# A change to a kernel

A Trainium2 kernel in raw Bass. Each change is traced through the code before it is run; then its result is given, and at the end why.

## The inputs

From the reference program:

~~~python
kernel_name = 'mk_seq_postln_d4_jaxref_r8_6eb67b'
~~~

The reference program's inputs, by name, type and shape:

~~~text
L0_attn_x: float32 [16, 256, 128]
L0_attn_Wq: float32 [128, 128]
L0_attn_bq: float32 [128]
L0_attn_Wk: float32 [128, 128]
L0_attn_bk: float32 [128]
L0_attn_Wv: float32 [128, 128]
L0_attn_bv: float32 [128]
L0_attn_Wo: float32 [128, 128]
L0_attn_bo: float32 [128]
L0_ffn_router_w: float32 [128, 8]
L0_ffn_w1: float32 [8, 128, 512]
L0_ffn_b1: float32 [8, 512]
L0_ffn_w2: float32 [8, 512, 128]
L0_ffn_b2: float32 [8, 128]
L1_attn_W: float32 [384, 128]
L1_attn_b: float32 [384]
L1_ffn_W_r: float32 [128, 128]
L1_ffn_W_k: float32 [128, 128]
L1_ffn_W_v: float32 [128, 128]
L1_ffn_mu_r: float32 [128]
L1_ffn_mu_k: float32 [128]
L2_attn_Wq: float32 [128, 128]
L2_attn_Wk: float32 [128, 128]
L2_attn_Wv: float32 [128, 128]
L2_attn_Wo: float32 [128, 128]
L2_ffn_W_r: float32 [128, 128]
L2_ffn_W_k: float32 [128, 128]
L2_ffn_W_v: float32 [128, 128]
L2_ffn_mu_r: float32 [128]
L2_ffn_mu_k: float32 [128]
L3_attn_W_q: float32 [128, 64]
L3_attn_W_k: float32 [128, 64]
L3_attn_W_v: float32 [128, 64]
L3_attn_W_o: float32 [64, 128]
L3_ffn_gate_w: float32 [16, 128]
L3_ffn_w1: float32 [16, 128, 512]
L3_ffn_w2: float32 [16, 512, 128]
~~~

## The kernel

This version passes the check below. Parts that the changes do not touch are left out, as marked.

~~~python
from contextlib import ExitStack
import numpy as np
import concourse.bass as bass
from concourse import mybir
P = 128
D = 128
SEQS = 16
S = 256
TILES = SEQS * S // P
HEADS = 16
DH = D // HEADS
SLOTS = 4
# ... lines 13 to 19 left out
E3 = 16
# ... lines 21 to 33 left out
COLS = ["bq0", "bk0", "bq1", "bk1", "mr1", "mk1", "mr2", "mk2"]
ROWS = ["bv0", "bo0", "bv1"]
class Seq:
    def __init__(self, n, slot, least, turn):
        self.n, self.slot, self.least, self.turn = n, slot, least, turn
    def back(self, k):
        return self.n - (k if isinstance(self.n, int) else min(k, self.least))
def sweep(eng, lags, step, n=SEQS, lead=0):
    def peeled(s):
        step(lambda k: Seq(s - k, (s - k) % SLOTS, s - k, (s - k) // SLOTS) if 0 <= s - k < n else None)
    first = lags - 1 + lead
    full = n - first
    for s in range(first):
        peeled(s)
    with eng.Fori(0, full // SLOTS) as i:
        for c in range(SLOTS):
            s0 = first + c
            step(lambda k: Seq(SLOTS * i + (s0 - k), (s0 - k) % SLOTS, s0 - k,
                               i + (s0 - k) // SLOTS))
    for s in range(first + full // SLOTS * SLOTS, n + lags - 1):
        peeled(s)
# ... lines 55 to 58 left out
        self.res, self.res_sb = slots("res", [P, 2, D]), sem("res_sb" + name)
        self.st, self.ln_st = slots("st", [P, 2, 6]), sem("ln_st" + name)
# ... lines 61 to 63 left out
        self.ln_x = sem("ln_x" + name)
def behind(at, k):
    return lambda i: at(i + k)
def wait(eng, sem, n):
    if isinstance(n, int) and n <= 0:
        return
    eng.wait_ge(sem, n)
# ... lines 71 to 73 left out
def post_norm_stack(nc, x, mats, cols, rows, router0, pack0,
                    w_l3, wo_l3, gate, pack3, out):
    with ExitStack() as ctx:
        def sb(name, shape, dt=F32, at=ctx):
            return at.enter_context(nc.sbuf_tensor(name, shape, dt))
        def sem(name):
            return ctx.enter_context(nc.semaphore(name))
        xg = sb("xg", [P, TILES, D])
        wm = sb("wm", [P, len(MATS), D])
        cv = sb("cv", [P, len(COLS)])
# ... lines 84 to 86 left out
        row1 = sb("row1", [1, len(ROWS) * D])
        rowb = sb("rowb", [P, len(ROWS), D])
        ident = sb("ident", [P, P])
# ... lines 90 to 93 left out
        hide_k = sb("hide_k", [P, 2, P], BF16)
# ... lines 95 to 100 stand in the diff
        every = Norm(sb, sem, "")
        mixed = Norm(sb, sem, "_m")
        res, res_sb, ln_x = every.res, every.res_sb, every.ln_x
        zero_col = sb("zero_col", [P, 1])
        xr = [sb(f"xr{i}", [P, 2, 2, RW]) for i in range(SLOTS)]
        xrt = [sb(f"xrt{i}", [P, S]) for i in range(2)]
        EM = max(E0, E3)
        NG = GROUPS0 + 1
        LD = 64
        rw0 = sb("rw0", [P, E0])
        rw3 = sb("rw3", [P, E3])
        wl = sb("wl", [P, 3, LD])
        wo = sb("wo", [P, D])
# ... lines 114 to 120 left out
        zt = sb("zt", [P, CAP3 * RW // P])
# ... lines 122 to 127 stand in the diff
        topi = [sb(f"topi{i}", [P, 2, 8], U32) for i in range(2)]
# ... lines 129 to 139 left out
        sm = [sb(f"sm{i}", [P, 4, 2]) for i in range(2)]
# ... lines 141 to 149 stand in the diff
            mt = [sb(f"mt{i}", [6 * HP, S], BF16, mem) for i in range(2)]
            ob = sb("ob", [P, 4, S], F32, mem)
            rc = [sb(f"rc{i}", [P, 2, HEADS], F32, mem) for i in range(2)]
# ... lines 153 to 158 stand in the diff
        p0 = psum("p0", [P, 512])
        p1 = psum("p1", [P, 512])
# ... lines 161 to 165 left out
        consts_v = sem("consts_v")
        w_in = sem("w_in")
        x_first = sem("x_first")
        x_in = sem("x_in")
# ... lines 170 to 174 left out
        xt_sb = sem("xt_sb")
# ... lines 176 to 189 left out
        stack_zero = sem("stack_zero")
# ... lines 191 to 197 left out
        ont_ps = sem("ont_ps")
# ... lines 199 to 205 stand in the diff
        rows_moved = [sem(f"rows_moved{i}") for i in range(SLOTS)]
        xrt_ps, xrt_sb = sem("xrt_ps"), sem("xrt_sb")
        SPLITS = 16 * (2 * len(PAIRS) + 1)
        def mat(name):
            return wm[:, MATS.index(name), :]
        def col(name):
            return cv[:, COLS.index(name):COLS.index(name) + 1]
        def row(name):
# ... lines 214 to 226 left out
        def transpose_x(pe, q, done):
            pe.wait_ge(x_loaded[q.slot], 16 * (done // SLOTS + q.turn + 1))
            pe.transpose(p0[:, 0:P], xs[q.slot][:, 0, :], ident[:, :])
            pe.transpose(p0[:, P:S], xs[q.slot][:, 1, :], ident[:, :]).then_inc(xt_ps, 1)
# ... lines 231 to 241 stand in the diff
        def norm_rstd(pool, q, done, of=None):
            of = of or every
            wait_apart(pool, of.ln_mv, 2 * (done + q.n + 1), passed)
            nc.gpsimd.tensor_scalar(of.ve[q.slot][:, :, :], of.mv[q.slot][:, :, 1:2], EPS, None,
                                    ALU.add).then_inc(of.ln_ve, 1)
# ... lines 247 to 258 stand in the diff
        T0 = 4
        V0 = T0 + 1
        assert (V0 + 4) % 8 == 1
        def heads_sync(sp, a, g, n, routed):
            def step(at):
                if (q := at(0)):
                    load_x(sp, q, g, n)
                if (q := at(4)):
                    sp.wait_ge(mt_sb, a + q.n + 1)
                    for of_pair in range(2):
                        r = HALF * of_pair + MAX_AT
                        sp.dma_start(qs[q.slot][r:r + 2 * DH + 1:DH, :, :],
                                     mt[q.slot % 2][3 * HP * of_pair:3 * HP * (of_pair + 1), :]).then_inc(mrows[q.slot], 16)
# ... lines 272 to 278 stand in the diff
                    for part in range(3):
                        wait_apart(sp, parts_sb, 3 * (a + q.n) + part + 1, passed)
                        for r, of in enumerate(PAIRS):
                            for i, stack in enumerate((qs, ks)):
# ... lines 283 to 292 left out
        def by_half(dst, left, right, first=True):
# ... lines 294 to 297 left out
        def heads_tensor(pe, a, g, causal, layer, routed):
# ... lines 299 to 372 left out
            def between(at, j, u):
# ... lines 374 to 377 left out
                if j == 1 and (q := at(0)):
                    xq = xt[q.slot][:, 1:1 + S]
# ... lines 380 to 468 left out
            def step(at):
                for j in range(8):
                    for u in range(2):
                        scores(at(3) if j >= T0 else at(4), (j - T0) % 8, at(2) if j >= M0 else at(3), (j - M0) % 8, u)
                        between(at, j, u)
                    if (q := at(3) if j >= V0 else at(4)):
                        times_v(q, (j - V0) % 8)
# ... lines 476 to 530 left out
        def heads_vector(dve, a, n, causal, layer, routed):
# ... lines 532 to 556 left out
            def step(at):
                for j in range(8):
# ... lines 559 to 606 left out
                    if routed:
                        if j >= 5 and (q := at(6)):
                            choose(dve, q, 0, E0, 2, p1[:, 0:2 * E0], j - 5)
                        if j < 3 and (q := at(7)):
                            choose(dve, q, 0, E0, 2, p1[:, 0:2 * E0], j + 3)
                        if j >= 2 and j != 4 and (q := at(7)):
                            put(dve, q, 0, E0, 2, base0, p0[:, S:S + 2 * E0], j - 2 if j < 4 else j - 3)
                        if j < 2 and (q := at(8)):
# ... lines 615 to 621 stand in the diff
                    wait_apart(pool, place_sb, q.n + 1, passed)
                    number(pool, q, 0, xr[q.slot][:, :, :, D:D + 1])
                    scatter(pool, q, 0, xr[q.slot][:, 0], xs0)
                if layer == 0 and (q := at(3)):
# ... lines 626 to 638 left out
        pt0, pt1, pm0, pm1, po0, po1 = (b[:, i, :] for b in (pt, pm, po) for i in range(2))
        with ExitStack() as mem:
            kq = [sb(f"kq{i}", [P, 2, S], F32, mem) for i in range(2)]
            v1 = [sb(f"v1_{i}", [P, 2, D], F32, mem) for i in range(2)]
            vn = [sb(f"vn{i}", [P, 2, D], F32, mem) for i in range(2)]
            e1 = [sb(f"e1_{i}", [P, 2, S], F32, mem) for i in range(2)]
            m1 = [sb(f"m1_{i}", [P, 2], F32, mem) for i in range(2)]
# ... lines 646 to 669 stand in the diff
                    wait(pe, e1_sb, 2 * q.back(1))
                    for t in range(2):
                        last = pe.matmul((pt1, pm1)[s][:, t * S:t * S + S], kq[s][:, 1, t * P:t * P + P], kq[s][:, 0, :],
                                         start=True, stop=True)
                    last.then_inc(s1_ps, 1)
                if (q := at(0)):
                    pe.wait_ge(xt_sb, g + q.n + 1)
                    wait(pe, kq_sb, 2 * q.n)
                    xq = xt[q.slot][:, 1:1 + S]
                    pe.matmul(p1[:, 0:S], mat("q1"), xq, start=True, stop=True)
                    pe.matmul(p1[:, S:2 * S], mat("k1"), xq, start=True, stop=True).then_inc(kq_ps, 1)
                    wait(pe, v1_sb, q.n)
                    for t in range(2):
                        last = pe.matmul(pt0[:, t * P:t * P + P], xq[:, t * P:t * P + P], mat("v1"),
# ... lines 684 to 698 stand in the diff
                                             accum_out=sum1[s][:, t:t + 1]).then_inc(e1_sb, 1)
                if (q := at(0)):
                    act.wait_ge(kq_ps, q.n + 1)
                    wait(act, s1_ps, q.back(1))
# ... lines 703 to 705 left out
            sweep(act, 6, step)
        def single_vector(dve, n):
            def step(at):
                at = behind(at, 1)
# ... lines 710 to 721 stand in the diff
                    nc.vector.tensor_reduce(m1[s][:, :], (pt1, pm1)[s][:, :].rearrange("p (t k) -> p t k", t=2), AX.X,
                                            ALU.max).then_inc(s1_nb, 1)
                    dve.wait_ge(s1_nb, 2 * q.n + 1)
                    nc.vector.tensor_scalar(nb1[s][:, :], m1[s][:, :], -1.0 / D, None,
                                            ALU.mult).then_inc(s1_nb, 1)
                if (q := at(0)):
                    s = q.slot % 2
                    dve.wait_ge(v1_ps, q.n + 1)
                    wait(dve, vn_sb, 2 * (q.back(1)))
# ... lines 731 to 770 stand in the diff
                    for t in range(2):
# ... lines 772 to 807 stand in the diff
                    s = q.slot % 2
                    dve.wait_ge(vf_ps, a + q.n + 1)
                    nc.vector.tensor_tensor(gv[s][:, :, :], pt1[:, 0:S].rearrange("p (t d) -> p t d", t=2),
                                            rs[q.slot][:, :, :], ALU.mult).then_inc(gv_sb, 1)
                    dve.wait_ge(gv_sb, a + q.n + 1)
# ... lines 813 to 836 stand in the diff
            zq = [sb(f"zq{i}", [P, 2, LD], F32, mem) for i in range(2)]
            den = [sb(f"den{i}", [P, 2], F32, mem) for i in range(2)]
            den2 = [sb(f"den2_{i}", [P, 2], F32, mem) for i in range(2)]
            inv3 = [sb(f"inv3_{i}", [P, 2], F32, mem) for i in range(SLOTS)]
            o3 = [sb(f"o3_{i}", [P, 2, LD], F32, mem) for i in range(2)]
            ot3 = [sb(f"ot3_{i}", [P, P], F32, mem) for i in range(2)]
            xt3 = [sb(f"xt3_{i}", [P, S], F32, mem) for i in range(2)]
        t3_ps, tok_ps, low_sb, el_sb, qt3_sb, vt3_sb, tok_sb = (sem(s) for s in (
            "t3_ps", "tok_ps", "low_sb", "el_sb", "qt3_sb", "vt3_sb", "tok_sb"))
        a3_ps, z3_ps, am_sb, zq_sb, den_sb = (sem(s) for s in ("a3_ps", "z3_ps", "am_sb", "zq_sb", "den_sb"))
        o3_ps, o3_sb, ot3_ps, ot3_sb, y3_ps = (sem(s) for s in ("o3_ps", "o3_sb", "ot3_ps", "ot3_sb", "y3_ps"))
        def linear_sync(sp, g, n):
            def step(at):
                if (q := at(0)):
                    load_x(sp, q, g, n)
                if (q := at(6)):
                    wait_apart(sp, ln_x, 2 * (n + q.n + 1), passed)
                    sp.dma_start(xg[:, bass.ds(2 * q.n, 2), :], rows3[q.slot][:, :, 0:D]).then_inc(rows_moved[q.slot], 16)
            sweep(sp, 7, step)
        def linear_tensor(pe, g, n, a):
            logits, ranks = pm0[:, S:S + 2 * E3], pm1[:, S:S + 2 * E3]
            def step(far):
# ... lines 859 to 865 stand in the diff
                    pe.wait_ge(am_sb, 2 * (q.n + 1))
                    wait(pe, o3_sb, q.n)
                    if far(6):
                        pe.wait_ge(xrt_sb, a + far(6).n + 1)
                    k0, k1 = tok[q.slot][:, 0, 1, :], tok[q.slot][:, 1, 1, :]
# ... lines 871 to 887 stand in the diff
                        pe.wait_ge(lg_sb, a + far(6).n + 1)
                    k0, k1 = tok[q.slot][:, 0, 1, :], tok[q.slot][:, 1, 1, :]
# ... lines 890 to 895 stand in the diff
                    wait(pe, res_sb, n + q.n)
                    pe.transpose(po1[:, 0:P], o3[q.slot % 2][:, :, :].rearrange("p t d -> p (t d)"),
                                 ident[:, :]).then_inc(ot3_ps, 1)
                if (q := far(5)):
# ... lines 900 to 902 left out
                    wait(pe, xrt_sb, a + q.n)
                    pe.transpose(po0[:, S:S + P], rows3[q.slot][:, 0, 0:D], ident[:, :])
                    pe.transpose(po0[:, S + P:2 * S], rows3[q.slot][:, 1, 0:D], ident[:, :]).then_inc(xrt_ps, 1)
                if (q := at(0)):
# ... lines 907 to 920 stand in the diff
                    wait(pe, res_sb, n + q.n)
                    if far(7):
                        pe.wait_ge(rank_sb, a + far(7).n + 1)
# ... lines 924 to 928 left out
                if (q := far(5)):
                    pe.wait_ge(xrt_sb, a + q.n + 1)
                    if at(1):
                        pe.wait_ge(zq_sb, at(1).n + 1)
                    wait(pe, lg_sb, a + q.n)
                    for t in range(2):
                        last = pe.matmul(logits[:, t * E3:t * E3 + E3], xt3[q.slot % 2][:, t * P:t * P + P], rw3[:, :],
                                         start=True, stop=True)
                    last.then_inc(lg_ps, 1)
            sweep(pe, 8, step)
        def linear_scalar(act, g, a):
            def step(far):
                at = behind(far, 1)
# ... lines 942 to 945 left out
                if (q := at(2)):
                    act.wait_ge(ot3_ps, q.n + 1)
                    wait(act, y3_ps, q.back(1))
                    nc.scalar.copy(ot3[q.slot % 2][:, :], po1[:, 0:P]).then_inc(ot3_sb, 1)
                if (q := far(5)):
                    act.wait_ge(xrt_ps, a + q.n + 1)
                    wait(act, lg_ps, a + q.back(1))
                    nc.scalar.copy(xt3[q.slot % 2][:, :], po0[:, S:2 * S]).then_inc(xrt_sb, 1)
                if (q := at(0)):
# ... lines 955 to 968 stand in the diff
        def linear_vector(dve, n, a):
            logits, ranks = pm0[:, S:S + 2 * E3], pm1[:, S:S + 2 * E3]
            def step(far):
# ... lines 972 to 1009 left out
# ... lines 1010 to 1016 stand in the diff
                    dve.wait_ge(el_sb, 2 * q.n + 2)
                    nc.vector.scalar_tensor_tensor(tok[q.slot][:, :, :, :].rearrange("p a b c -> p (a b c)"),
                                                   pt0[:, 0:S], 0.0, el[s][:, :], ALU.max, ALU.add).then_inc(tok_sb, 1)
# ... lines 1020 to 1036 left out
            def step(at):
                if (q := at(8)):
                    wait_apart(pool, place_sb, a + q.n + 1, passed)
                    number(pool, q, a, rows3[q.slot][:, :, D:D + 1])
                    scatter(pool, q, 0, rows3[q.slot], xs3)
                if (q := at(3)):
                    norm_rstd(pool, q, n)
            sweep(pool, 9, step)
        def load_x_only(sp, lags, g, n):
            def step(at):
                if (q := at(0)):
                    load_x(sp, q, g, n)
# ... lines 1049 to 1178 left out
        def ranks_tensor(pe, q, a, E, bank):
            pe.wait_ge(sel_sb, a + q.n + 1)
            pe.wait_ge(seen_sb, a // SEQS + a + q.n + 1)
            wait(pe, rank_sb, a + q.n)
            s, before = sel[q.slot], seen[q.slot][:, 0:E]
            pe.matmul(bank[:, 0:E], upto16[:, :], s[:, 0, 0:E], start=True, stop=False)
            pe.matmul(bank[:, 0:E], ones16[:, :], before, start=False, stop=True)
            pe.matmul(bank[:, E:2 * E], upto16[:, :], s[:, 1, 0:E], start=True, stop=False)
            pe.matmul(bank[:, E:2 * E], ones16[:, :], s[:, 0, 0:E], start=False, stop=False)
            pe.matmul(bank[:, E:2 * E], ones16[:, :], before, start=False, stop=True).then_inc(rank_ps, 1)
# ... lines 1189 to 1289 left out
            def step(at):
                if (q := at(1)) and (first or not (isinstance(q.n, int) and q.n < SLOTS)):
                    e = sp.value_load(g_exp[0:1, bass.ds(q.n, 1)], min_val=0, max_val=E0 - 1) if first else q.n
                    wait_apart(sp, yt_sb, a + q.back(3), passed)
                    load_weights(q.slot, e)
                if (q := at(0)):
                    if first:
                        r = sp.value_load(g_off[0:1, bass.ds(q.n, 1)], min_val=0, max_val=E0 * ROOM0 + 7 * S)
                    else:
                        r = q.n * CAP3
                    wait_apart(sp, to_row_sb, a + q.back(3), passed)
                    sp.dma_start(xe[q.slot][:, 0:2, :], rows_in[bass.ds(r, 2 * P), :].rearrange("(t p) d -> p t d", p=P)
                                 ).then_inc(rows_in_sb[q.slot], 16)
                    if not first:
                        sp.dma_start(xe[q.slot][0:T - 2 * P, 2, :], rows_in[bass.ds(r + 2 * P, T - 2 * P), :]
                                     ).then_inc(rows_in_sb[q.slot], 16)
# ... lines 1306 to 1338 left out
            def step(at):
                if (q := at(1)):
                    wait(act, yt_ps, a + q.back(1))
                    for c in range(FC):
                        act.wait_ge(he_ps, 4 * (a + q.n) + c + 1)
                        nc.scalar.activation(he[q.slot % 2][:, c, 0:T], hb[c][:, 0:T], ACT.Gelu_apprx_tanh,
                                             bias=we[q.slot][:, B1_AT + c:B1_AT + c + 1] if biased else zero_col[:, :]
                                             ).then_inc(he_sb, 1)
            sweep(act, 4, step, n)
        def experts_vector(dve, a, T, n, biased):
# ... lines 1349 to 1351 left out
            def step(at):
# ... lines 1353 to 1369 left out
                if (q := at(3)):
                    dve.wait_ge(ye_ps, a + q.n + 1)
                    wait(dve, grp_out[q.slot], outs + 16 * k * q.turn)
                    for i, j, m in whole:
                        last = nc.vector.tensor_copy(ye[q.slot][0:m, i:j, :],
# ... lines 1375 to 1383 stand in the diff
        OUTS3 = 16 * 3 * E3 // SLOTS
        def experts_pool(pool, a, T, n, rows):
            if a:
                pool.wait_ge(zeroed, 48)
            def step(at):
                if (q := at(3)):
                    pool.wait_ge(to_row_sb, a + q.n + 1)
                    wait_apart(pool, ye_sb, a + q.n + 1, passed)
                    for i, m in pieces(T):
                        pool.indirect_dma_start(
                            out=rows, out_offset=bass.IndirectOffsetOnAxis(ap=to_row[q.slot][0:m, i:i + 1], axis=0),
                            in_=ye[q.slot][0:m, i, :], in_offset=None).then_inc(grp_out[q.slot], 16)
# ... lines 1396 to 1399 left out
            def step(at):
                if (q := at(0)):
                    wait_apart(sp, mixed.res_sb, a + q.back(3), passed)
                    for c in range(choices):
                        sp.dma_start(yr[q.slot][:, :, c, :],
                                     rows[bass.ds(SPARE + c * SEQS * S + q.n * S, S), :].rearrange("(t p) d -> p t d", p=P)
                                     ).then_inc(gathered[q.slot], 16)
                then(at)
            sweep(sp, lags, step)
        def combine_pool(pool, a, then=None):
            def step(at):
                if then:
                    then(behind(at, 6))
                if (q := at(3)):
                    norm_rstd(pool, q, a, mixed)
# ... lines 1415 to 1457 left out
        N = SEQS
        CONSTS_V = 3 * SLOTS + 3 + SLOTS + 3
        block = ctx.enter_context(nc.Block())
        @block.sync
# ... lines 1462 to 1475 stand in the diff
                         zt[:, 0:2 * RW].unsqueeze(1).to_broadcast([P, 8, 2 * RW])).then_inc(zeroed, 16)
# ... lines 1477 to 1490 left out
        def _(pe):
# ... lines 1492 to 1495 left out
            by_half(po1[:, 0:2], ident[:, :], cv[:, 0:2]).then_inc(rows_ps, 1)
            pe.wait_ge(rows_sb, SPREAD)
            heads_tensor(pe, 0, 0, False, 0, True)
# ... lines 1499 to 1514 stand in the diff
            linear_scalar(act, 5 * N, N)
            experts_scalar(act, NG, CAP3, E3, False)
        @block.vector
        def _(dve):
# ... lines 1519 to 1536 left out
            nc.vector.tensor_scalar(omu[:, :], cv[:, COLS.index("mr1"):COLS.index("mr1") + 4], -1.0, 1.0,
                                    ALU.mult, ALU.add).then_inc(consts_v, 1)
# ... lines 1539 to 1546 left out
            dve.wait_ge(x_in, 16)
            count_from_zero()
            heads_vector(dve, 0, 0, False, 0, True)
# ... lines 1550 to 1558 stand in the diff
            experts_vector(dve, NG, CAP3, E3, False)
            for s in rows_moved:
                dve.wait_ge(s, 48 * (N // SLOTS))
            combine_vector(dve, N, 1, 32 * N)
        @block.gpsimd
        def _(pool):
# ... lines 1565 to 1604 left out
            pool.wait_ge(consts, CONSTS + 2 * SLOTS + 1)
# ... lines 1606 to 1614 stand in the diff
_INS = ["x", "mats", "cols", "rows", "router0", "pack0", "w_l3", "wo_l3", "gate", "pack3"]
def kernel(**inputs):
# ... lines 1617 to 1636 left out
    cols = [col_by_dim(a["L0_attn_bq"]), col_by_dim(a["L0_attn_bk"]), b1[0:D], b1[D:2 * D],
# ... lines 1638 to 1662 left out
~~~

## The check

Each version is built for the chip and then run in the instruction-level simulator with its race detector on. The run must end, and the outputs must be finite and agree with the reference within bounds. A version can fail by a data race, a semaphore race, a deadlock, NaN or inf, wrong values, a read of memory that it has not written, or a refusal by the build. The simulator fills memory that was never written with NaN and refuses most reads of bytes that still belong to an earlier tile.

## Change 1, to the kernel above

~~~diff
--- before.py
+++ after.py
@@ -95,6 +95,7 @@
         hide_q = sb("hide_q", [P, 2, P], BF16)
         half = sb("half", [P, 2])
         omu = sb("omu", [P, 4])
+        w_before = sb("w_before", [P, 4, D])
         xs = [sb(f"xs{i}", [P, 2, D]) for i in range(SLOTS)]
         rows3 = [sb(f"rows3_{i}", [P, 2, RW]) for i in range(SLOTS)]
         xt = [sb(f"xt{i}", [P, 1 + S]) for i in range(SLOTS)]
@@ -122,6 +123,7 @@
         spare = sb("spare", [P, SLOTS, 4])
         HALF, HP, MAX_AT = P // 2, HEADS // 2, 6
         ks = [sb(f"ks{i}", [P, HP, S], BF16) for i in range(SLOTS)]
+        qs = [sb(f"qs{i}", [P, HP, S], BF16) for i in range(SLOTS)]
         va = [sb(f"va{i}", [P, 2, HEADS, 32]) for i in range(SLOTS)]
         lg = [sb(f"lg{i}", [P, 2, EM]) for i in range(2)]
         top = [sb(f"top{i}", [P, 2, 8]) for i in range(2)]
@@ -141,9 +143,7 @@
         gs = [sb(f"gs{i}", [P, 2, EM]) for i in range(2)]
         run = [sb(f"run{i}", [P, EM]) for i in range(2)]
         with ExitStack() as mem:
-            qs = [sb(f"qs{i}", [P, HP, S], BF16, mem) for i in range(SLOTS)]
             ex = [sb(f"ex{i}", [P, 4, S], F32, mem) for i in range(2)]
-            parts = [sb(f"parts{i}", [P, 3, 2, S], BF16, mem) for i in range(2)]
             mx = [sb(f"mx{i}", [P, 2, 2, HP], F32, mem) for i in range(2)]
             mr = [sb(f"mr{i}", [P, 2, 2, HP], F32, mem) for i in range(2)]
             mp = [sb(f"mp{i}", [P, 2, 2, 3, HP], BF16, mem) for i in range(2)]
@@ -153,6 +153,7 @@
             on = [sb(f"on{i}", [P, 2, D], F32, mem) for i in range(2)]
             ont = [sb(f"ont{i}", [P, S], F32, mem) for i in range(2)]
             xb = [sb(f"xb{i}", [P, 2, D], F32, mem) for i in range(SLOTS)]
+            parts = [sb(f"parts{i}", [P, 3, 2, S], BF16, mem) for i in range(2)]
         PAIRS = [(0, 0), (1, 0), (2, 0), (0, 1), (1, 1), (0, 2)]
         def psum(name, shape, dt=F32):
             return ctx.enter_context(nc.psum_tensor(name, shape, dt))
@@ -199,7 +200,7 @@
         ont_sb = sem("ont_sb")
         y_ps = sem("y_ps")
         xb_sb = sem("xb_sb")
-        W_IN = 16 * 8
+        W_IN = 16 * 8 + 16
         FIRST = 2
         CONSTS = 21
         cleared = sem("cleared")
@@ -231,11 +232,12 @@
         def copy_xt(act, q, done):
             act.wait_ge(xt_ps, done + q.n + 1)
             nc.scalar.copy(xt[q.slot][:, 1:1 + S], p0[:, 0:S]).then_inc(xt_sb, 1)
-        def norm_stats(dve, q, done, of=None):
+        def norm_stats(dve, q, done, of=None, bank=None):
             of = of or every
             dve.wait_ge(of.res_sb, done + q.n + 1)
             for t in range(2):
-                nc.vector.bn_stats(of.st[q.slot][:, t, :], of.res[q.slot][:, t, :]).then_inc(of.ln_st, 1)
+                row = of.res[q.slot][:, t, :] if bank is None else bank[:, t * P:t * P + P]
+                nc.vector.bn_stats(of.st[q.slot][:, t, :], row).then_inc(of.ln_st, 1)
             for t in range(2):
                 wait_apart(dve, of.ln_st, 2 * (done + q.n) + 1 + t, passed)
                 nc.vector.bn_aggr(of.mv[q.slot][:, t, :], of.st[q.slot][:, t, :]).then_inc(of.ln_mv, 1)
@@ -247,12 +249,13 @@
             pool.wait_ge(of.ln_ve, done + q.n + 1)
             nc.gpsimd.tensor_tensor(of.rstd[q.slot][:, :, :], of.ve[q.slot][:, :, :],
                                     half[:, :].unsqueeze(2), ALU.pow).then_inc(of.ln_rs, 1)
-        def norm_apply(dve, q, done, of=None, rows=None):
+        def norm_apply(dve, q, done, of=None, bank=None, rows=None):
             of = of or every
             dve.wait_ge(of.ln_rs, done + q.n + 1)
             for t in range(2):
+                row = of.res[q.slot][:, t:t + 1, :] if bank is None else bank[:, t * P:t * P + P].unsqueeze(1)
                 to = rows[:, t:t + 1, 0:D] if rows is not None else xg[:, bass.ds(2 * q.n + t, 1), :]
-                nc.vector.tensor_scalar(to, of.res[q.slot][:, t:t + 1, :],
+                nc.vector.tensor_scalar(to, row,
                                         of.mv[q.slot][:, t, 0:1], of.rstd[q.slot][:, t, :],
                                         ALU.subtract, ALU.mult).then_inc(of.ln_x, 1)
         M0 = 1
@@ -272,7 +275,7 @@
                 if (q := at(1)):
                     if a == 0:
                         sp.wait_ge(consts_v, CONSTS_V)
-                    sp.wait_ge(stack_zero, SLOTS * (1 if a == 0 else 2))
+                    sp.wait_ge(stack_zero, SLOTS)
                     wait_apart(sp, ts_ps, 16 * (a + q.back(3)), passed)
                     sp.dma_start(qs[q.slot][MAX_AT::DH, :, :].rearrange("r h k -> r (h k)"),
                                  zt[:, 0:S // 2].bitcast(BF16)).then_inc(stacked[q.slot], 16)
@@ -615,7 +618,7 @@
                             put(dve, q, 0, E0, 2, base0, p0[:, S:S + 2 * E0], j + 5)
             sweep(dve, 9 if routed else 6, step, lead=SLOTS if routed else 0)
         def heads_pool(pool, a, n, layer, routed):
-            for i in range(SLOTS):
+            for i in range(SLOTS if layer == 0 else 0):
                 nc.gpsimd.memset(qs[i][:, :, :].rearrange("p h k -> p (h k)").bitcast(F32), 0.0).then_inc(stack_zero, 1)
             def step(at):
                 if routed and (q := at(8)):
@@ -646,24 +649,29 @@
             nb1 = [sb(f"nb1_{i}", [P, 2], F32, mem) for i in range(2)]
             sum1 = [sb(f"sum1_{i}", [P, 2], F32, mem) for i in range(2)]
             inv1 = [sb(f"inv1_{i}", [P, 2], F32, mem) for i in range(2)]
+            wrow = [sb(f"wrow{i}", [P, 2, 2], F32, mem) for i in range(SLOTS)]
+            yr = [sb(f"yr{i}", [P, 2, 2, D], F32, mem) for i in range(SLOTS)]
+            part = [sb(f"part{i}", [P, 2, D], F32, mem) for i in range(2)]
         kq_ps, kq_sb, v1_ps, v1_sb = sem("kq_ps"), sem("kq_sb"), sem("v1_ps"), sem("v1_sb")
         s1_ps, s1_nb, e1_sb = sem("s1_ps"), sem("s1_nb"), sem("e1_sb")
-        inv1_sb, vn_sb, y1_ps = sem("inv1_sb"), sem("vn_sb"), sem("y1_ps")
+        inv1_sb, vn_sb = sem("inv1_sb"), sem("vn_sb")
         def single_tensor(pe, g, n):
             def step(at):
-                if (q := at(0)):
-                    wait(pe, xt_sb, g + q.n)
-                    transpose_x(pe, q, g)
+                first = at(0)
                 at = behind(at, 1)
                 if (q := at(3)):
                     s = q.slot % 2
                     pe.wait_ge(vn_sb, 2 * (q.n + 1))
-                    wait(pe, res_sb, n + q.back(1))
+                    wait(pe, ln_x, 2 * (n + q.back(1)))
                     for i in range(2):
+                        y = (po0, po1)[s][:, i * P:i * P + P]
                         for t in range(2):
-                            last = pe.matmul((po0, po1)[s][:, i * P:i * P + P], e1[s][:, t, i * P:i * P + P],
-                                             vn[s][:, t, :], start=(t == 0), stop=(t == 1))
-                    last.then_inc(y1_ps, 1)
+                            pe.matmul(y, e1[s][:, t, i * P:i * P + P], vn[s][:, t, :], start=(t == 0), stop=False)
+                        last = pe.matmul(y, xt[q.slot][:, 1 + i * P:1 + i * P + P], ident[:, :], start=False, stop=True)
+                    last.then_inc(res_sb, 1)
+                if (q := first):
+                    wait(pe, xt_sb, g + q.n)
+                    transpose_x(pe, q, g)
                 if (q := at(1)):
                     s = q.slot % 2
                     pe.wait_ge(kq_sb, 2 * (q.n + 1))
@@ -684,15 +692,22 @@
                                          start=True, stop=True)
                     last.then_inc(v1_ps, 1)
             sweep(pe, 6, step)
-        def single_scalar(act, g):
+        def single_scalar(act, g, n):
             def step(at):
                 if (q := at(0)):
                     copy_xt(act, q, g)
                 at = behind(at, 1)
+                if (q := at(2)):
+                    s = q.slot % 2
+                    act.wait_ge(inv1_sb, q.n + 1)
+                    act.wait_ge(v1_sb, q.n + 1)
+                    wait(act, res_sb, n + q.back(1))
+                    for t in range(2):
+                        nc.scalar.mul(vn[s][:, t, :], v1[s][:, t, :], inv1[s][:, t:t + 1]).then_inc(vn_sb, 1)
                 if (q := at(1)):
                     s = q.slot % 2
                     act.wait_ge(s1_nb, 2 * q.n + 2)
-                    wait(act, y1_ps, q.back(1))
+                    wait(act, res_sb, n + q.back(1))
                     for t in range(2):
                         nc.scalar.activation(e1[s][:, t, :], (pt1, pm1)[s][:, t * S:t * S + S], ACT.Exp,
                                              bias=nb1[s][:, t:t + 1], scale=1.0 / D,
@@ -710,12 +725,8 @@
                 if (q := at(2)):
                     s = q.slot % 2
                     dve.wait_ge(e1_sb, 2 * (q.n + 1))
+                    wait(dve, vn_sb, 2 * q.back(1))
                     nc.vector.reciprocal(inv1[s][:, :], sum1[s][:, :]).then_inc(inv1_sb, 1)
-                    dve.wait_ge(inv1_sb, q.n + 1)
-                    dve.wait_ge(v1_sb, q.n + 1)
-                    for t in range(2):
-                        nc.vector.tensor_scalar(vn[s][:, t, :], v1[s][:, t, :], inv1[s][:, t:t + 1], None,
-                                                ALU.mult).then_inc(vn_sb, 1)
                 if (q := at(1)):
                     s = q.slot % 2
                     dve.wait_ge(s1_ps, q.n + 1)
@@ -731,40 +742,34 @@
                     nc.vector.tensor_tensor(v1[s][:, :, :], pt0[:, 0:S].rearrange("p (t d) -> p t d", t=2),
                                             row("bv1").unsqueeze(1).to_broadcast([P, 2, D]), ALU.add).then_inc(v1_sb, 1)
                 if (q := at(4)):
-                    norm_apply(dve, q, n)
+                    norm_apply(dve, q, n, bank=(po0, po1)[q.slot % 2])
                 if (q := at(3)):
-                    dve.wait_ge(y1_ps, q.n + 1)
-                    add_x(dve, q, (po0, po1)[q.slot % 2])
-                    norm_stats(dve, q, n)
+                    norm_stats(dve, q, n, bank=(po0, po1)[q.slot % 2])
             return step
-        def add_x(dve, q, bank):
-            nc.vector.tensor_tensor(res[q.slot][:, :, :], bank[:, 0:S].rearrange("p (t d) -> p t d", t=2),
-                                    xg[:, bass.ds(2 * q.n, 2), :], ALU.add).then_inc(res_sb, 1)
         with ExitStack() as mem:
-            mix = [sb(f"mix{i}", [P, 2, S], F32, mem) for i in range(2)]
-            before = [sb(f"before{i}", [P, 2, S], F32, mem) for i in range(2)]
             rs = [sb(f"rs{i}", [P, 2, D], F32, mem) for i in range(SLOTS)]
             kr = [sb(f"kr{i}", [P, S], F32, mem) for i in range(2)]
             ka = [sb(f"ka{i}", [P, S], F32, mem) for i in range(2)]
             gv = [sb(f"gv{i}", [P, 2, D], F32, mem) for i in range(2)]
-        before_sb, mix_sb, r_ps, k_ps = sem("before_sb"), sem("mix_sb"), sem("r_ps"), sem("k_ps")
+        mix_w, r_ps, k_ps = sem("mix_w"), sem("r_ps"), sem("k_ps")
         r_sb, kr_sb, ka_sb, vf_ps, gv_sb = sem("r_sb"), sem("kr_sb"), sem("ka_sb"), sem("vf_ps"), sem("gv_sb")
-        def mixing_tensor(pe, a, g, layer):
+        def mixing_weights(act):
+            act.wait_ge(w_in, W_IN)
+            act.wait_ge(consts_v, CONSTS_V)
+            kinds = (("r1", "mr1"), ("m1", "mk1"), ("r2", "mr2"), ("m2", "mk2"))
+            for i, (w, mu) in enumerate(kinds):
+                nc.scalar.mul(w_before[:, i, :], mat(w), omu[:, i:i + 1]).then_inc(mix_w, 1)
+            act.wait_ge(mix_w, 4)
+            for w, mu in kinds:
+                nc.scalar.mul(mat(w), mat(w), col(mu)).then_inc(mix_w, 1)
+        def mixing_tensor(pe, a, g, n, layer):
+            now = [mat(f"{w}{layer}") for w in "rm"]
+            before = [w_before[:, 2 * layer - 2 + c, :] for c in range(2)]
+            pe.wait_ge(mix_w, 8)
             def step(at):
                 if (q := at(0)):
                     wait(pe, xt_sb, g + q.n)
                     transpose_x(pe, q, g)
-                at = behind(at, 1)
-                if (q := at(1)):
-                    s = q.slot % 2
-                    pe.wait_ge(mix_sb, 2 * (a + q.n + 1))
-                    wait(pe, r_sb, a + q.n)
-                    for t in range(2):
-                        last = pe.matmul(p1[:, t * P:t * P + P], mix[s][:, 0, t * P:t * P + P], mat(f"r{layer}"),
-                                         start=True, stop=True)
-                    last.then_inc(r_ps, 1)
-                    wait(pe, kr_sb, a + q.n)
-                    pe.matmul(pt0[:, 0:S], mat(f"m{layer}"), mix[s][:, 1, :], start=True, stop=True).then_inc(k_ps, 1)
                 if (q := at(2)):
                     pe.wait_ge(ka_sb, a + q.n + 1)
                     wait(pe, gv_sb, a + q.n)
@@ -772,36 +777,40 @@
                         last = pe.matmul(pt1[:, t * P:t * P + P], ka[q.slot % 2][:, t * P:t * P + P],
                                          mat(f"w{layer}"), start=True, stop=True)
                     last.then_inc(vf_ps, 1)
-            sweep(pe, 5, step)
+                if (q := at(1)):
+                    x_now, x_before = xt[q.slot][:, 1:1 + S], xt[q.slot][:, 0:S]
+                    pe.wait_ge(xt_sb, g + q.n + 1)
+                    wait(pe, kr_sb, a + q.n)
+                    pe.matmul(pt0[:, 0:S], now[1], x_now, start=True, stop=False)
+                    pe.matmul(pt0[:, 0:S], before[1], x_before, start=False, stop=True).then_inc(k_ps, 1)
+                    wait(pe, r_sb, a + q.n)
+                    if isinstance(q.n, int) and q.n == 0:
+                        pe.wait_ge(res_sb, n)
+                    for t in range(2):
+                        r = p1[:, t * P:t * P + P]
+                        pe.matmul(r, x_now[:, t * P:t * P + P], now[0], start=True, stop=False)
+                        last = pe.matmul(r, x_before[:, t * P:t * P + P], before[0], start=False, stop=True)
+                    last.then_inc(r_ps, 1)
+            sweep(pe, 4, step)
         def mixing_scalar(act, a, g, layer):
             def step(at):
                 if (q := at(0)):
                     copy_xt(act, q, g)
-                    act.wait_ge(xt_sb, g + q.n + 1)
-                    wait(act, mix_sb, 2 * (a + q.back(1)))
-                    for c in range(2):
-                        nc.scalar.mul(before[q.slot % 2][:, c, :], xt[q.slot][:, 0:S],
-                                      omu[:, 2 * layer - 2 + c:2 * layer - 1 + c]).then_inc(before_sb, 1)
-                at = behind(at, 1)
                 if (q := at(1)):
+                    s = q.slot % 2
+                    act.wait_ge(k_ps, a + q.n + 1)
+                    wait(act, ka_sb, a + q.back(1))
+                    nc.scalar.activation(kr[s][:, :], pt0[:, 0:S], ACT.Relu).then_inc(kr_sb, 1)
                     act.wait_ge(r_ps, a + q.n + 1)
+                    wait(act, gv_sb, a + q.back(3))
                     nc.scalar.activation(rs[q.slot][:, :, :], p1[:, 0:S].rearrange("p (t d) -> p t d", t=2),
                                          ACT.Sigmoid).then_inc(r_sb, 1)
-                    act.wait_ge(k_ps, a + q.n + 1)
-                    wait(act, ka_sb, a + q.back(1))
-                    nc.scalar.activation(kr[q.slot % 2][:, :], pt0[:, 0:S], ACT.Relu).then_inc(kr_sb, 1)
-            sweep(act, 5, step)
-        def mixing_vector(dve, a, g, n, layer):
-            def step(at):
-                at = behind(at, 1)
-                if (q := at(0)):
-                    s = q.slot % 2
-                    wait(dve, k_ps, a + q.back(1))
-                    for c, mu in ((0, "mr"), (1, "mk")):
-                        dve.wait_ge(before_sb, 2 * (a + q.n) + 1 + c)
-                        nc.vector.scalar_tensor_tensor(mix[s][:, c, :], xt[q.slot][:, 1:1 + S],
-                                                       col(f"{mu}{layer}"), before[s][:, c, :],
-                                                       ALU.mult, ALU.add).then_inc(mix_sb, 1)
+                    act.wait_ge(kr_sb, a + q.n + 1)
+                    wait(act, vf_ps, a + q.back(1))
+                    nc.scalar.activation(ka[s][:, :], kr[s][:, :], ACT.Square).then_inc(ka_sb, 1)
+            sweep(act, 4, step)
+        def mixing_vector(dve, a, n):
+            def step(at):
                 if (q := at(3)):
                     norm_apply(dve, q, n)
                 if (q := at(2)):
@@ -813,24 +822,18 @@
                     nc.vector.tensor_tensor(res[q.slot][:, :, :], gv[s][:, :, :], xg[:, bass.ds(2 * q.n, 2), :],
                                             ALU.add).then_inc(res_sb, 1)
                     norm_stats(dve, q, n)
-            sweep(dve, 5, step)
-        def mixing_pool(pool, a, n):
-            def step(at):
-                at = behind(at, 1)
-                if (q := at(1)):
-                    s = q.slot % 2
-                    pool.wait_ge(kr_sb, a + q.n + 1)
-                    wait(pool, vf_ps, a + q.back(1))
-                    nc.gpsimd.tensor_tensor(ka[s][:, :], kr[s][:, :], kr[s][:, :], ALU.mult).then_inc(ka_sb, 1)
+            sweep(dve, 4, step)
+        def mixing_pool(pool, n):
+            def step(at):
                 if (q := at(2)):
                     norm_rstd(pool, q, n)
-            sweep(pool, 5, step)
+            sweep(pool, 4, step)
         with ExitStack() as mem:
-            qt3 = [sb(f"qt3_{i}", [LD, S], F32, mem) for i in range(2)]
-            vt3 = [sb(f"vt3_{i}", [LD, S], F32, mem) for i in range(2)]
-            lowt = [sb(f"lowt{i}", [LD, S], F32, mem) for i in range(2)]
+            qt3 = [sb(f"qt3_{i}", [P, S], F32, mem) for i in range(2)]
+            vt3 = [sb(f"vt3_{i}", [P, S], F32, mem) for i in range(2)]
+            lowt = [sb(f"lowt{i}", [P, S], F32, mem) for i in range(2)]
             low = [sb(f"low{i}", [P, S], F32, mem) for i in range(2)]
-            elt = [sb(f"elt{i}", [LD, S], F32, mem) for i in range(2)]
+            elt = [sb(f"elt{i}", [P, S], F32, mem) for i in range(2)]
             el = [sb(f"el{i}", [P, S], F32, mem) for i in range(2)]
             tok = [sb(f"tok{i}", [P, 2, 2, LD], F32, mem) for i in range(SLOTS)]
             am = [sb(f"am{i}", [P, 3, P], F32, mem) for i in range(2)]
@@ -859,7 +862,6 @@
                 at = behind(far, 1)
                 if (q := far(0)):
                     wait(pe, xt_sb, g + q.n)
-                    wait(pe, vt3_sb, q.back(1))
                     transpose_x(pe, q, g)
                 if (q := at(2)):
                     s = q.slot % 2
@@ -871,17 +873,13 @@
                     pe.matmul(po0[:, 0:LD], am[s][:, 0, :], k0, start=True, stop=True)
                     pe.matmul(po0[:, LD:2 * LD], am[s][:, 1, :], k0, start=True, stop=False)
                     pe.matmul(po0[:, LD:2 * LD], am[s][:, 2, :], k1, start=False, stop=True).then_inc(o3_ps, 1)
-                if (q := far(7)):
-                    if far(4):
-                        pe.wait_ge(res_sb, n + far(4).n + 1)
-                    ranks_tensor(pe, q, a, E3, ranks)
                 if (q := at(1)):
                     s = q.slot % 2
                     pe.wait_ge(qt3_sb, q.n + 1)
                     pe.wait_ge(vt3_sb, q.n + 1)
                     wait(pe, am_sb, 2 * q.n)
-                    pe.matmul(pt1[:, 0:S], vt3[s][:, 0:P], qt3[s][:, :], start=True, stop=True)
-                    pe.matmul(pt1[:, S:S + P], vt3[s][:, P:S], qt3[s][:, P:S], start=True, stop=True).then_inc(a3_ps, 1)
+                    pe.matmul(pt1[:, 0:S], vt3[s][LD:P, 0:P], qt3[s][LD:P, :], start=True, stop=True)
+                    pe.matmul(pt1[:, S:S + P], vt3[s][LD:P, P:S], qt3[s][LD:P, P:S], start=True, stop=True).then_inc(a3_ps, 1)
                     pe.wait_ge(tok_sb, q.n + 1)
                     wait(pe, zq_sb, q.n)
                     if far(6):
@@ -890,6 +888,10 @@
                     pe.matmul(pm0[:, 0:LD], upto[:, 0, :], k0, start=True, stop=True)
                     pe.matmul(pm0[:, LD:2 * LD], upto[:, 1, :], k0, start=True, stop=False)
                     pe.matmul(pm0[:, LD:2 * LD], upto[:, 0, :], k1, start=False, stop=True).then_inc(z3_ps, 1)
+                if (q := far(7)):
+                    if far(4):
+                        pe.wait_ge(res_sb, n + far(4).n + 1)
+                    ranks_tensor(pe, q, a, E3, ranks)
                 if (q := at(2)):
                     pe.wait_ge(o3_sb, q.n + 1)
                     wait(pe, ot3_sb, q.n)
@@ -907,14 +909,13 @@
                     xq = xt[q.slot][:, 1:1 + S]
                     pe.wait_ge(xt_sb, g + q.n + 1)
                     wait(pe, qt3_sb, q.n)
-                    pe.matmul(p1[0:LD, 0:S], wl[:, 0, :], xq, start=True, stop=True)
-                    if far(0):
-                        pe.wait_ge(xt_sb, g + far(0).n + 1)
-                    pe.matmul(p0[0:LD, S:2 * S], wl[:, 2, :], xq, start=True, stop=True).then_inc(t3_ps, 1)
+                    wait(pe, vt3_sb, q.n)
+                    pe.matmul(p1[:, 0:S], wl[:, 0:2, :].rearrange("p a b -> p (a b)"), xq,
+                              start=True, stop=True).then_inc(t3_ps, 1)
                     wait(pe, tok_sb, q.n)
                     for t in range(2):
                         last = pe.matmul(pt0[:, t * P:t * P + P], xq[:, t * P:t * P + P],
-                                         wl[:, 0:2, :].rearrange("p a b -> p (a b)"), start=True, stop=True)
+                                         wl[:, 1:3, :].rearrange("p a b -> p (a b)"), start=True, stop=True)
                     last.then_inc(tok_ps, 1)
                 if (q := at(2)):
                     pe.wait_ge(ot3_sb, q.n + 1)
@@ -955,14 +956,14 @@
                     s = q.slot % 2
                     act.wait_ge(t3_ps, q.n + 1)
                     wait(act, a3_ps, q.back(1))
-                    nc.scalar.copy(vt3[s][:, :], p0[0:LD, S:2 * S]).then_inc(vt3_sb, 1)
+                    nc.scalar.copy(vt3[s][LD:P, :], p1[0:LD, 0:S]).then_inc(vt3_sb, 1)
                     wait(act, el_sb, 2 * q.back(1))
-                    nc.scalar.activation(lowt[s][:, :], p1[0:LD, 0:S], ACT.Relu, scale=-1.0).then_inc(low_sb, 1)
+                    nc.scalar.activation(lowt[s][LD:P, :], p1[LD:P, 0:S], ACT.Relu, scale=-1.0).then_inc(low_sb, 1)
                     act.wait_ge(tok_ps, q.n + 1)
                     nc.scalar.activation(low[s][:, :], pt0[:, 0:S], ACT.Relu, scale=-1.0).then_inc(low_sb, 1)
                     act.wait_ge(low_sb, 2 * q.n + 1)
                     wait(act, tok_sb, q.back(1))
-                    nc.scalar.activation(elt[s][:, :], lowt[s][:, :], ACT.Exp, scale=-1.0).then_inc(el_sb, 1)
+                    nc.scalar.activation(elt[s][LD:P, :], lowt[s][LD:P, :], ACT.Exp, scale=-1.0).then_inc(el_sb, 1)
                     act.wait_ge(low_sb, 2 * q.n + 2)
                     nc.scalar.activation(el[s][:, :], low[s][:, :], ACT.Exp, scale=-1.0).then_inc(el_sb, 1)
             sweep(act, 8, step)
@@ -1010,7 +1011,7 @@
                 if (q := at(0)):
                     s = q.slot % 2
                     dve.wait_ge(el_sb, 2 * q.n + 1)
-                    nc.vector.scalar_tensor_tensor(qt3[s][:, :], p1[0:LD, 0:S], 0.0, elt[s][:, :], ALU.max,
+                    nc.vector.scalar_tensor_tensor(qt3[s][LD:P, :], p1[LD:P, 0:S], 0.0, elt[s][LD:P, :], ALU.max,
                                                    ALU.add).then_inc(qt3_sb, 1)
                 routing(5, 5)
                 if (q := at(0)):
@@ -1375,9 +1376,6 @@
                                                      po1[0:m, i * D:j * D].rearrange("p (t d) -> p t d", d=D))
                     last.then_inc(ye_sb, 1)
             sweep(dve, 4, step, n, lead=0 if a else SLOTS)
-        wrow = [sb(f"wrow{i}", [P, 2, 2]) for i in range(SLOTS)]
-        yr = [sb(f"yr{i}", [P, 2, 2, D]) for i in range(SLOTS)]
-        part = [sb(f"part{i}", [P, 2, D]) for i in range(2)]
         wrow_sb, part_sb = sem("wrow_sb"), sem("part_sb")
         gathered = [sem(f"gathered{i}") for i in range(SLOTS)]
         OUTS0 = 16 * 2 * NG // SLOTS
@@ -1462,14 +1460,6 @@
         def _(sp):
             sp.dma_start(xg[:, 0:2 * FIRST, :], x[0:2 * FIRST].rearrange("t p d -> p t d")).then_inc(x_first, 16)
             sp.dma_start(wm[:, :, :], mats.rearrange("p (m d) -> p m d", d=D)).then_inc(w_in, 16)
-            sp.dma_start(cv[:, :], cols).then_inc(w_in, 16)
-            sp.dma_start(row1[:, :], rows).then_inc(w_in, 16)
-            sp.dma_start(rw0[:, :], router0).then_inc(w_in, 16)
-            sp.dma_start(rw3[:, :], gate).then_inc(w_in, 16)
-            sp.dma_start(wl[:, :, :], w_l3.rearrange("p (m d) -> p m d", d=LD)).then_inc(w_in, 16)
-            for t in range(2):
-                sp.dma_start(wo[t * LD:t * LD + LD, :], wo_l3).then_inc(w_in, 16)
-            sp.dma_start(xg[:, 2 * FIRST:, :], x[2 * FIRST:].rearrange("t p d -> p t d")).then_inc(x_in, 16)
             heads_sync(sp, 0, 0, 0, True)
             sp.wait_ge(consts, CONSTS)
             sp.dma_start(xs0[E0 * ROOM0:E0 * ROOM0 + 8 * S, :].rearrange("(e p r) d -> p e (r d)", p=P, e=8),
@@ -1499,16 +1489,26 @@
             list_tensor(pe)
             experts_tensor(pe, 0, S, NG)
             single_tensor(pe, N, N)
-            mixing_tensor(pe, 0, 2 * N, 1)
+            mixing_tensor(pe, 0, 2 * N, 2 * N, 1)
             heads_tensor(pe, N, 3 * N, True, 2, False)
-            mixing_tensor(pe, N, 4 * N, 2)
+            mixing_tensor(pe, N, 4 * N, 4 * N, 2)
             linear_tensor(pe, 5 * N, 5 * N, N)
             experts_tensor(pe, NG, CAP3, E3)
         @block.scalar
         def _(act):
+            act.dma_start(cv[:, :], cols).then_inc(w_in, 16)
+            act.dma_start(row1[:, :], rows).then_inc(w_in, 16)
+            act.dma_start(xg[:, 2 * FIRST:, :], x[2 * FIRST:].rearrange("t p d -> p t d")).then_inc(x_in, 16)
+            act.dma_start(rw0[:, :], router0).then_inc(w_in, 16)
+            act.dma_start(rw3[:, :], gate).then_inc(w_in, 16)
+            act.dma_start(wl[:, 1:3, :], w_l3[:, 0:2 * LD].rearrange("p (m d) -> p m d", d=LD)).then_inc(w_in, 16)
+            act.dma_start(wl[:, 0, :], w_l3[:, 2 * LD:]).then_inc(w_in, 16)
+            for t in range(2):
+                act.dma_start(wo[t * LD:t * LD + LD, :], wo_l3).then_inc(w_in, 16)
             heads_scalar(act, 0, 0, False, True)
+            mixing_weights(act)
             experts_scalar(act, 0, S, NG, True)
-            single_scalar(act, N)
+            single_scalar(act, N, N)
             mixing_scalar(act, 0, 2 * N, 1)
             heads_scalar(act, N, 3 * N, True, False)
             mixing_scalar(act, N, 4 * N, 2)
@@ -1550,9 +1550,9 @@
             list_vector(dve)
             experts_vector(dve, 0, S, NG, True)
             combine_vector(dve, 0, 2, 0, then=single_vector(dve, N))
-            mixing_vector(dve, 0, 2 * N, 2 * N, 1)
+            mixing_vector(dve, 0, 2 * N)
             heads_vector(dve, N, 3 * N, True, 2, False)
-            mixing_vector(dve, N, 4 * N, 4 * N, 2)
+            mixing_vector(dve, N, 4 * N)
             dve.wait_ge(wt_sb, 5 * N)
             count_from_zero()
             linear_vector(dve, 5 * N, N)
@@ -1606,9 +1606,9 @@
             heads_pool(pool, 0, 0, 0, True)
             experts_pool(pool, 0, S, NG, yd0)
             combine_pool(pool, 0, then=lambda at: (q := at(4)) and norm_rstd(pool, q, N))
-            mixing_pool(pool, 0, 2 * N)
+            mixing_pool(pool, 2 * N)
             heads_pool(pool, N, 3 * N, 2, False)
-            mixing_pool(pool, N, 4 * N)
+            mixing_pool(pool, 4 * N)
             linear_pool(pool, 5 * N, N)
             experts_pool(pool, NG, CAP3, E3, yd3)
             combine_pool(pool, N)
~~~

### Trace

1. Hunks, in order.
- New `w_before` [P,4,D]; `qs` becomes permanent; `parts` moves to the end of the heads stack.
- `W_IN` grows to 144.
- `norm_stats` and `norm_apply` gain `bank`.
- `stack_zero` is waited at SLOTS only, and the memset runs for layer 0 only.
- `wrow`, `yr`, `part` move into the single-head stack.
- Single layer: the residual is added by PE through `xt` and `ident`, PE increments `res_sb`, `vn` moves to ACT, and `y1_ps` and `add_x` go.
- Mixing: `mix` and `before` buffers go, `mixing_weights` scales the weights, the square moves from Pool to ACT, and the sweeps shrink from 5 to 4.
- Linear: q and v come from one matmul into `p1`, its buffers use partitions 64..127, and `far(7)` moves after `at(1)`.
- Nine weight DMAs now exist, eight of them on ACT, with the `x_in` load also there. Call sites follow.

2. `w_in` count: wm, cv, row1, rw0, rw3, two wl and two wo make 9, and 9*16 = 144 = `W_IN`. The `wl` columns are now (w2, w0, w1). `wl[:, 1:3]` gives the old `tok` operand, and `wl[:, 0:2]` puts v on partitions 0..63 and q on 64..127 of `p1`, which is how ACT and DVE read them. The counts and layout agree.

3. `qs` zeros: the stack is no longer shared, so rows cleared once stay clear, apart from rows the same DMAs rewrite. SP waits for 4, and layer 0 gives 4.

4. Could `xt[q.slot]` be overwritten before the single layer's residual matmul? `at(3)` is sequence s-4 and `first` is s, which share a slot. The matmul is issued before `transpose_x`, and `copy_xt` waits for `xt_ps`. TensorE matmuls complete in program order (the Trainium skill, TensorE page), so the copy follows the read.

5. Bank reuse in the single layer: PE writes `(po0, po1)[s]` for q after `wait(pe, ln_x, 2 * (n + q.back(1)))`, so `norm_apply` of q-2 is done. For each i the group starts with `t == 0` and closes on the `ident` matmul before the next i opens. The next `start` clears the bank's bits only after the earlier group has closed.

6. `vn` on ACT: q waits for `inv1_sb` q+1, `v1_sb` q+1 and `res_sb` n+q-1, which frees `vn[s]` of q-2. DVE rewrites `inv1[s]` and `v1[s]` only after `vn_sb` 2(q-1). At step s, ACT handles s-3 and DVE's reciprocal of s-3 is at the front of its group, needing `e1_sb` from ACT's step s-1. No cycle shows. `res_sb` from PE starts after DVE's inverse of that layer, and mixing's DVE increments follow `vf_ps`, so the two producers do not overlap.

7. Mixing weights: `omu` columns run mr1, mk1, mr2, mk2 and `kinds` has the same order. `before` takes 2*layer-2+c. The in-place scaling waits for `mix_w` 4, and PE waits for 8. Scaling rows of W by mu equals scaling the partitions of x. Values hold.

8. Mixing buffers: `kr[s]` waits for `ka_sb` q-1, `ka[s]` for `vf_ps` q-1, `rs[slot]` for `gv_sb` q-3. PE rewrites `pt0` after `kr_sb` q, `p1` after `r_sb` q, `pt1` after `gv_sb` q. Steady state is ordered.

9. The stacks share a base, so offsets are recomputed. Mixing before: mix 0..4096, before ..8192, rs ..12288, kr ..14336, ka ..16384, gv 16384..18432. Mixing after: rs 0..4096, kr ..6144, ka ..8192, gv 8192..10240. Linear (a tile costs its bytes on all partitions): qt3 0..2048, vt3 ..4096, lowt ..6144, low ..8192, elt 8192..10240, el ..12288, tok ..16384, am from 16384.
So `gv[0]` now lies exactly under `elt[0]`, and `gv[1]` under `elt[1]`.

10. Does `vt3` collide with `rs`? `vt3[0]` is `rs[2]` (sequence 14), and PE's `vf` of 15 waited for `gv_sb` a+15, so that read is over. `vt3[1]` is `rs[3]` (sequence 15), written at q=1 after PE's `wait(pe, qt3_sb, 1)`, which DVE raises after all its mixing work. Both are ordered.

11. Does `elt[0]` collide with `gv[0]`? The last user of `gv[0]` is sequence 14: DVE writes it (`gv_sb` reaches a+15), then reads it in `tensor_tensor(res[q.slot]..., gv[s]..., xg...)`, which increments `res_sb`. PE's `vf` of 15 waits only for `gv_sb` a+15, the write. The read comes after that increment.
On the linear side, ACT at q=0 runs vt3, lowt, low, then `elt[s][LD:P, :]`. Its waits are `t3_ps` 1, `tok_ps` 1, `low_sb` 1; `wait(act, a3_ps, q.back(1))`, the `el_sb` one and the `tok_sb` one have counts at or below 0 and emit nothing. PE before `t3_ps` 1 waits for `xt_sb` and `x_loaded`; `qt3_sb`, `vt3_sb`, `tok_sb` are at 0. None of these names `res_sb`, `ln_st` or `ln_x` of mixing sequence 14. The guard `pe.wait_ge(res_sb, n)` exists in `mixing_tensor` only.

12. Could an unseen line close it? `load_x` is left out. It must wait for the normed rows of its own sequence, which for q 0 and 1 lie far below sequence 14. If it waited for the whole previous layer the pair would be ordered; that is not printed. The head of `linear_scalar` (942 to 945) is also left out.

13. Did the earlier layout have the same pair? There `gv[0]` at 16384 lay under `am`, whose `am_sb` follows `a3_ps` and so `qt3_sb` from DVE. `elt` lay under `rs[0]` and `rs[1]`, whose reads PE had covered through `gv_sb`. The exposure is new.

14. Mixing 1 to heads: `gv` lies under mx, mr, mp, mt and the start of ob, which appear to follow DVE's maxima. Single to mixing: `gv` lies over `e1`, written after `vf_ps`. Those close as far as printed.

15. The moved `far(7)`: PE now waits for `lg_sb` of far(6) before it issues the ranks of far(7). Whether DVE waits for those ranks first is in left-out lines. `yr` and `wrow` against the experts' buffers is likewise unseen.

16. Forecast: arithmetic, counts and operands hold. The firmest fault is the unordered pair of step 11, DVE's read of `gv[0]` for sequence 14 in mixing 2 against ACT's write of `elt[0]` for sequence 0 of linear. A race detector would report it even where timing keeps them apart. The unseen load wait leaves real doubt.

Verdict before the run: it fails with a data race (chance of passing: 46 in 100).

### Result

The version failed with a data race.

~~~text
RaceCondition: Single-core race (core 0)
WRITE(elt0) without proper synchronization with prior op READ(gv0) which is DVE instruction #2270, but this WRITE is only synchronized with DVE instructions through #2269.
Prior Instruction I-19461 : DVE TensorTensor wait:S[gv_sb]>=31 out=[dt.float32@res2_set:[[256, 128], [1, 256]]] in=[dt.float32@gv0_set:[[256, 128], [1, 256]], dt.float32@xg_set+3584:[[4096, 128], [1, 256]]] op=AluOpType.add  update:S[res_sb]++1
Current Instruction I-14548 : ACT Activation wait:S[low_sb]>=1 out=[dt.float32@elt0_set+16384:[[256, 64], [1, 256]]] in=[dt.float32@lowt0_set+16384:[[256, 64], [1, 256]], 0, -1, 0] func=ActivationFunctionType.Exp  update:S[el_sb]++1
~~~

## Trying a fix

Step 11 found this: the prior op is DVE's residual add reading `gv0` (its wait for 31 is N+15, sequence 14), the current one ACT's first `elt0` write. The repair must put `res_sb` before `t3_ps`; PE's `linear_tensor` can copy the guard of `mixing_tensor`.

~~~diff
--- before.py
+++ after.py
@@ -911,4 +911,6 @@
                     wait(pe, qt3_sb, q.n)
                     wait(pe, vt3_sb, q.n)
+                    if isinstance(q.n, int) and q.n == 0:
+                        pe.wait_ge(res_sb, n)
                     pe.matmul(p1[:, 0:S], wl[:, 0:2, :].rearrange("p a b -> p (a b)"), xq,
                               start=True, stop=True).then_inc(t3_ps, 1)
~~~

With `n` = 5N, PE passes only after DVE's last mixing add, and ACT's `t3_ps` wait carries that order to `elt0`. DVE reaches 5N without any later PE work, and the next increments follow `y3_ps`, so no deadlock or semaphore race should come. Sequence 0 is peeled, so its number is an integer. A second fault may hide in the moved ranks or in left-out lines, which keeps the chance below certainty. Chance of passing: 82 in 100.

The patched version passed the check.

The pass confirms that `res_sb` at 5N before `t3_ps` orders the pair; the patched version was not run on a chip. It cures the fault with slightly more order than needed: 5N - 1 covers sequence 14, so overlap with the add of sequence 15 is given up. The try's "must" is too strong: ACT could wait for `res_sb` just before `elt`'s Exp instead, and the guard need not stand before `t3_ps`. That the next `res_sb` increments "follow `y3_ps`" was a guess at left-out lines.

## Why change 1 failed

The message's rule is that a write must be synchronised with the last read of the same bytes, not only with the write before it; the Trainium skill's overview page calls unsynchronised access by independent engines a real hazard. ACT's own `gv_sb` waits in mixing reach only 28.

On a chip nothing holds ACT back, so `gv[0]` could be overwritten before it is read; whether timing does so is not run.

The trace in hindsight. The forecast was right, by the right cause: step 9 found the shared offset and step 11 decided it. The last sentence of step 11 leaves something out: `linear_tensor` also has `wait(pe, res_sb, n + q.n)`, which for q = 0 is the same wait. It stands in `at(2)`, two steps after the `at(0)` work that lets ACT write `elt[0]`, so it comes too late to order the pair.

Step 12's doubt is settled by the failing run: neither the left-out `load_x` nor the head of `linear_scalar` orders the pair. Step 13's protection of the older layout holds as printed, though the writer of `am` is left out. Step 14 leans on unseen waits for the heads buffers. Step 15's doubts about the moved `far(7)` ranks, and about `yr` and `wrow`, drew no report in the patched version, which keeps those lines. That closes them for the simulator only.

To carry over. When buffers in stacks that reuse one base are removed or resized, recompute the byte offsets on both sides of each phase change. For each new overlap, check that the next phase's first write to those bytes is ordered, by its own wait or through other engines, after the last use of the old tile, reads included, and not only after its last write.
